# A change to a kernel

A Trainium2 kernel in raw Bass. Each change is traced through the code before it is run; then its result is given, and at the end why.

## The inputs

From the reference program:

~~~python
kernel_name = 'mk_gnn_resnorm_d2_gnn_r32_d7d7f8'
~~~

The reference program's inputs, by name, type and shape:

~~~text
x: float32 [3125, 256]
src: int32 [50000]
dst: int32 [50000]
L0_gnn_W0: float32 [256, 512]
L0_gnn_b0: float32 [256]
L0_gnn_W1: float32 [256, 512]
L0_gnn_b1: float32 [256]
L1_gnn_W_self: float32 [256, 256]
L1_gnn_W_neigh: float32 [256, 256]
~~~

## The kernel

This version passes the check below. Parts that the changes do not touch are left out, as marked.

~~~python
from contextlib import ExitStack
import concourse.bass as bass
from concourse import mybir
N, E, F = 3125, 50000, 256
P = 125
NT = N // P
CH = E // P
PARTS = ((0, 112), (112, P))
BOTH = 16 * len(PARTS)
SLAB = N + 3
G = 4
W = 25
WT = P // W
NW = N // W
QW = 5
QKEY = NT * QW
QN = N // QW
QJ = 2
QS = P
SETS = [(0, 7), (7, 13), (13, 19), (19, 25)]
FILLS = len(SETS)
# ... lines 22 to 31 stand in the diff
YS = 2.0 ** 10
NSC = 8
NST = 16
PC = P + 1
REG = NT * PC
HELD = 8
# ... lines 38 to 40 left out
TINY = 2.0 ** -16
# ... lines 42 to 46 left out
DG = [(0, 9), (9, 17), (17, 25)]
F32, F16, I32, U16 = mybir.dt.float32, mybir.dt.float16, mybir.dt.int32, mybir.dt.uint16
# ... lines 49 to 52 left out
def gnn(nc, x, src, dst, w0, b0, w1, b1, wself, wneigh, out):
    ctx = ExitStack()
    with ctx:
        sem_names = set()
        def sem(name):
            assert name not in sem_names
            sem_names.add(name)
            return ctx.enter_context(nc.semaphore(name))
# ... lines 61 to 85 left out
        xs32 = xs[:, :, :].bitcast(F32)
# ... lines 87 to 89 left out
        hots = [bld(f"hots{i}", [QS, hi - lo, 2, 128], F16) for i, (lo, hi) in enumerate(SETS)]
        jobs = bld("jobs", [QS, QN, 2, 2], F16)
        iota128 = bld("iota128", [QS, 128], F16)
        matched = bld("matched", [1, 1], I32)
        general = Arena(hots_at, hots_at + 2 * NT * 256)
        key_hot = [general(f"key_hot{k}", [P, KEY], F16) for k in range(G)]
        src_hot = [general(f"src_hot{k}", [P, 128], F16) for k in range(G)]
        key_t = general("key_t", [P, CH + G], F32)
        srcp_t = general("srcp_t", [P, CH + G], F32)
# ... lines 99 to 107 stand in the diff
        woff = bld("woff", [P, NW], F32)
        held = [Arena(ct_at + (b * REG + HELD * PC) * 2, ct_at + (b + 1) * REG * 2) for b in range(19, NT)]
        w_t = [held[l]("w_t%d" % l, [128, 4, F], F32) for l in range(2)]
        ws_nat = held[2]("ws_nat", [128, 2, F], F32)
        wn_nat = held[2]("wn_nat", [128, 2, F], F32)
        w_parts = [held[3 + l]("w_parts%d" % l, [128, 2, 2, 2 * F], F16) for l in range(2)]
        onesf = held[5]("onesf", [1, 128], F32)
        identf = held[5]("identf", [128, 128], F32)
        bcol = held[5]("bcol", [128, 2], F32)
        squares = held[5]("squares", [128, 10], F32)
        norms = held[5]("norms", [128, 10], F32)
        stat = held[5]("stat", [128, NST], F32)
        stat_r = held[5]("stat_r", [NST, 2], F32)
        sv = held[5]("sv", [1, 2, NST], F32)
        sparse_sum = held[5]("sparse_sum", [1, 1], F32)
        bound = held[5]("bound", [1, NSC], F32)
        bound2 = held[5]("bound2", [1, NSC], F32)
# ... lines 125 to 130 stand in the diff
        quint = pre("quint", [EG, EWP], F16)
        piece = pre("piece", [EG, 2, EWP], F16)
# ... lines 133 to 141 left out
        onesq = pre("onesq", [P, P], F32)
        ones_h = pre("ones_h", [EG, EG], F16)
        before = pre("before", [EG, EQ, QN], F16)
# ... lines 145 to 147 left out
        pick = pre("pick", [EG, EQ, QN], F16)
        ones_row = pre("ones_row", [1, 128], F16)
        minus_row = pre("minus_row", [1, QN], F16)
        shift128 = pre("shift128", [P, 1], F32)
        row = pre("row", [P, 2, QN], F32)
        held_row = pre("held_row", [P, 2, QN], F32)
        fold = pre("fold", [P, QN], F32)
        row_key = pre("row_key", [P, QN], F32)
        row_src = pre("row_src", [P, QN], F32)
        row_hit = pre("row_hit", [P, QN], F32)
        hits = pre("hits", [P, len(PICKS)], F32)
        wdiag = pre("wdiag", [EG, 2, EQ, EG], F32)
        inc_f = pre("inc_f", [P, CH], F32)
        rev_f = pre("rev_f", [P, CH], F32)
        wcol = pre("wcol", [P, 1], F32)
        cover = pre("cover", [P, CH], F32)
# ... lines 164 to 168 left out
        w_nat = pre("w_nat", [128, 2, 2, 2 * F], F32)
        junk = pre("junk", [128, 2 * F], F32)
# ... lines 171 to 173 left out
        t2 = [lay(f"t2_{i}", [P, F], F32) for i in range(2)]
# ... lines 175 to 204 left out
        pair = [ctx.enter_context(nc.psum_tensor(f"pair{i}", [128, 8, 128], F32)) for i in range(2)]
        both = [t[:, :, :].rearrange("p (b w) c -> p b (w c)", b=2) for t in pair]
        bank = [pair[i // 2][:, 4 * (i % 2):4 * (i % 2) + 4, :].rearrange("p w c -> p (w c)") for i in range(4)]
        bank += [ctx.enter_context(nc.psum_tensor(f"bank{i}", [128, 512], F32)) for i in range(4, 8)]
        tr16 = [bank[4 + i][:, :].bitcast(F16).rearrange("p (k c) -> p k c", c=128) for i in range(2)]
# ... lines 210 to 212 left out
        out3 = [bank[i] for i in (7, 2, 0, 1, 5, 6, 3, 4)]
        const_ready = sem("const_ready")
# ... lines 215 to 221 stand in the diff
        stat_ready, stat_psum, stat_red, stat_row = sem("stat_ready"), sem("stat_psum"), sem("stat_red"), sem("stat_row")
        scale_row, scale_psum, scale_ready = sem("scale_row"), sem("scale_psum"), sem("scale_ready")
        table_ready, act_sums = sem("table_ready"), sem("act_sums")
        before_ready, firsts_b, pick_ready, picked = sem("before_ready"), sem("firsts_b"), sem("pick_ready"), sem("picked")
        firsts_copied = sem("firsts_copied")
        row_copied, cols_ready, cols_copied = sem("row_copied"), sem("cols_ready"), sem("cols_copied")
        squared, rooted = sem("squared"), sem("rooted")
        count_ready, counted, matched_ready = sem("count_ready"), sem("counted"), sem("matched_ready")
        slow_step, win_rows, bound_step = sem("slow_step"), sem("win_rows"), sem("bound_step")
        unscale_ready = sem("unscale_ready")
        win_hot, win_done, win_read = sem("win_hot"), sem("win_done"), sem("win_read")
        slab_ready, tr_zeroed, eye_added, deg_summed = sem("slab_ready"), sem("tr_zeroed"), sem("eye_added"), sem("deg_summed")
        tr_cleared = sem("tr_cleared")
        hot_ready, jobs_done = sem("hot_ready"), sem("jobs_done")
        win_free, tr_done, tr_free = sem("win_free"), sem("tr_done"), [sem("tr_free0"), sem("tr_free1")]
        slab_stored = [sem("slab_stored0"), sem("slab_stored1")]
# ... lines 238 to 257 left out
        dve_step, act_step, pool_step = sem("dve_step"), sem("act_step"), sem("pool_step")
        def halves(i):
# ... lines 260 to 263 left out
            at = (i - 4) * F
# ... lines 265 to 270 left out
        def _(sp):
            def load_edges(j, e, first, more):
                by_row = e.rearrange("(p c) -> p c", c=EQ * P)
                sp.dma_start(edges_i[:, j, 0:EQ * P], by_row).then_inc(first, 16)
                sp.dma_start(edges_i[0:EG - 1, j, EQ * P:EW], by_row[1:EG, 0:P]).then_inc(more, 16)
                sp.dma_start(edges_i[EG - 1:EG, j, EQ * P:EW], by_row[0:1, 0:P]).then_inc(more, 16)
            load_edges(1, dst, dst_loaded, dst_more)
            load_edges(0, src, src_loaded, src_loaded)
            sp.dma_start(w_nat[:, 0], w0.rearrange("(h p) k -> p h k", p=128)).then_inc(w_loaded, 16)
            sp.dma_start(w_nat[:, 1], w1.rearrange("(h p) k -> p h k", p=128)).then_inc(w_loaded, 16)
# ... lines 281 to 386 left out
        def _(pool):
# ... lines 388 to 425 left out
            nc.gpsimd.iota(wcol[:, :], [[0, 1]], base=0, channel_multiplier=1,
                           allow_small_or_imprecise_dtypes=True).then_inc(const_ready, 1)
            pool.wait_ge(const_ready, 9)
# ... lines 429 to 443 left out
            pool.sem_inc(a0_split, 2)
# ... lines 445 to 459 left out
            def y_low(T):
                pool.wait_ge(y_high, T + 1)
                out = part[T % 2]
                nc.gpsimd.tensor_tensor(out[:, F:2 * F], t2[(NT + T) % 2][:, :], out[:, 0:F], ALU.subtract).then_inc(y_ready, 1)
# ... lines 464 to 478 left out
        def _(dve):
# ... lines 480 to 485 left out
            def whole_part(out, given, size, step):
                step(v.tensor_scalar(out, given, 1.0 / size, 0.5 / size - 0.5, ALU.mult, ALU.add))
                step(v.tensor_scalar(out, out, ROUND, -ROUND, ALU.add, ALU.add))
            def noted(ins):
# ... lines 490 to 495 stand in the diff
            dve.wait_ge(win_rows, 2)
# ... lines 497 to 500 left out
            step(v.tensor_scalar(rest[:, :], edges_f[:, 1], 1.0 / QW, 0.5 / QW - 0.5, ALU.mult, ALU.add))
            step(v.tensor_scalar(quint[:, 0:EW], rest[:, :], ROUND, -ROUND, ALU.add, ALU.add))
            v.scalar_tensor_tensor(rest[:, :], quint[:, 0:EW], -float(QW), edges_f[:, 1], ALU.mult, ALU.add).then_inc(pieces_in, 1)
# ... lines 504 to 507 left out
            v.scalar_tensor_tensor(slot_no[:, :], block_no[:, :], float(QW), rest[:, :], ALU.mult, ALU.add).then_inc(pieces_in, 1)
            dve.wait_ge(firsts_copied, 2)
            dve.wait_ge(const_ready, 1)
            for g in range(EQ):
                v.tensor_scalar(pick[:, g, :], firsts[:, :], chunk_no[:, g:g + 1], None, ALU.is_equal).then_inc(pick_ready, 1)
            def unpack(k):
                lo, hi = PICKS[k]
                dve.wait_ge(row_copied, k + 1)
                step(v.scalar_tensor_tensor(held_row[:, :, lo:hi], row[:, :, lo:hi], float(PACK * PACK - PACK), row[:, :, lo:hi],
                                            ALU.is_lt, ALU.mult))
                step(v.tensor_tensor(fold[:, lo:hi], held_row[:, 0, lo:hi], held_row[:, 1, lo:hi], ALU.add))
                step(v.tensor_scalar(row_key[:, lo:hi], fold[:, lo:hi], 1.0 / PACK, -0.49, ALU.mult, ALU.add))
                v.tensor_scalar(row_key[:, lo:hi], row_key[:, lo:hi], ROUND, -ROUND, ALU.add, ALU.add).then_inc(cols_ready, 1)
# ... lines 521 to 526 stand in the diff
                lo, hi = SETS[k]
                n = 2 * (hi - lo)
                if t:
                    dve.wait_ge(win_done, FILLS * (t - 1) + k + 1)
                iota = iota128[:, :].rearrange("p (o a d) -> p o a d", o=1, d=2).broadcast_to([QS, n, 64, 2])
# ... lines 532 to 554 stand in the diff
                step(v.scalar_tensor_tensor(key[:, :, :], hi_f[:, 1], float(NT * W - W), by_chunk[1], ALU.mult, ALU.add))
                step(v.scalar_tensor_tensor(srcp[:, :, :], hi_f[:, 0], -float(P), by_chunk[0], ALU.mult, ALU.add))
                step(v.scalar_tensor_tensor(key[:, :, :], hi_f[:, 0], float(W), key[:, :, :], ALU.mult, ALU.add))
                v.engine_nop().then_inc(edge_keys, 2)
                step(v.tensor_reduce(wlim[:, 1, :], hi_f[:, 1], X, ALU.max))
                step(v.tensor_reduce(wlim[:, 0, :], hi_f[:, 1], X, ALU.min))
                for j in range(2):
                    for g in range(EQ):
                        last = v.tensor_scalar(wdiag[:, j, g, :], identf[0:EG, 0:EG], wlim[:, j, g:g + 1], None, ALU.mult)
                last.then_inc(diag_ready, 1)
# ... lines 565 to 581 left out
                v.tensor_scalar(lim[:, 6:7], lim[:, 5:6], 1.0, None, ALU.max).then_inc(win_lims, 1)
# ... lines 583 to 589 left out
            def bound_rows():
                dve.wait_ge(stat_psum, 1)
                v.tensor_reduce(stat_r[:, 0:1], bank[6][0:NST, 0:128], X, ALU.max).then_inc(stat_red, 1)
                v.tensor_reduce(stat_r[:, 1:2], bank[6][0:NST, 0:128], X, ALU.add).then_inc(stat_red, 1)
            def bounds():
                count = [0]
                def step(ins):
                    count[0] += 1
                    ins.then_inc(bound_step, 1)
                    dve.wait_ge(bound_step, count[0])
                dve.wait_ge(stat_row, 1)
                step(v.tensor_copy(sv[:, :, :], bank[6][0:1, 0:2 * NST].rearrange("p (a b) -> p a b", a=2)))
                step(v.tensor_tensor(bound[:, :], sv[:, 0, 0::2], sv[:, 0, 1::2], ALU.max))
                step(v.tensor_tensor(bound[:, 0:1], bound[:, 0:1], bound[:, 1:2], ALU.max))
                step(v.scalar_tensor_tensor(bound[:, 1:2], bound[:, 0:1], bound[:, 3:4], bound[:, 7:8], ALU.mult, ALU.add))
                step(v.tensor_tensor(bound[:, 7:8], bound[:, 1:2], bound[:, 4:5], ALU.mult))
                step(v.tensor_tensor(sparse_sum[:, :], sv[:, 1, 12:13], sv[:, 1, 13:14], ALU.add))
                step(v.tensor_scalar(bound[:, 2:3], sparse_sum[:, :], 1.43 * F ** 0.5, None, ALU.mult))
                step(v.tensor_scalar(bound[:, 5:6], bound[:, 5:6], 1.0, None, ALU.add))
                step(v.tensor_scalar(bound2[:, :], bound[:, :], 1e-13, None, ALU.max))
                step(v.tensor_scalar(svi[:, 0:NSC], bound2[:, :].bitcast(I32), 0x7F800000, None, ALU.bitwise_and))
# ... lines 611 to 619 stand in the diff
                dve.wait_ge(scale_ready, 1)
                v.tensor_tensor(unscale[:, 0:2], scales[:, NSC:NSC + 2], scales[:, NSC + 3:NSC + 5], ALU.mult
                                ).then_inc(unscale_ready, 1)
                v.tensor_scalar(unscale[:, 2:4], scales[:, NSC + 5:NSC + 7], 1.0 / YS, None, ALU.mult
                                ).then_inc(unscale_ready, 1)
                dve.wait_ge(unscale_ready, 2)
                v.tensor_tensor(unscale[:, 4:6], unscale[:, 0:2], scales[:, 1:NSC:6], ALU.mult).then_inc(unscale_ready, 1)
                v.tensor_tensor(unscale[:, 6:7], unscale[:, 3:4], scales[:, 2:3], ALU.mult).then_inc(unscale_ready, 1)
            def w_low(i):
                dve.wait_ge(w_hi, i + 1)
                hi, lo, w, by = halves(i)
                v.scalar_tensor_tensor(lo, w, by, hi, ALU.mult, ALU.subtract).then_inc(w_split, 1)
# ... lines 632 to 651 left out
                                        ALU.is_equal).then_inc(hot_ready, 1)
# ... lines 653 to 684 stand in the diff
                        own_low(own[1] + 1)
                for g in (1, 3):
                    tr_copy(NT - 1, g)
            with dve.If(total < E):
                general_table()
                clear_tr()
                bound_rows()
                bounds()
                scales_out()
# ... lines 694 to 697 left out
                with dve.Fori(1, NT) as t:
                    for u in range(WT):
                        general_hots(t * WT + u)
                        if u == 1:
                            v.tensor_copy(xstage[:, :], xs32[:, ds(t - 1, 1), :].rearrange("p o f -> p (o f)")).then_inc(own_staged, 1)
# ... lines 703 to 831 left out
        def _(act):
            a = nc.scalar
            act.sem_inc(win_free, 2)
            for free in tr_free:
                act.sem_inc(free, 1)
            def as_float(j, n):
                a.activation(edges_f[:, j], edges_i[:, j], ACT.Copy).then_inc(floats_ready, 1)
# ... lines 839 to 845 left out
            a.activation(firsts[:, 0:4 * P], bank[0][0:EG, 0:4 * P], ACT.Copy).then_inc(firsts_copied, 1)
            a.activation(firsts[:, 4 * P:QN], bank[1][0:EG, 0:P], ACT.Copy).then_inc(firsts_copied, 1)
            act.wait_ge(pieces_in, 2)
# ... lines 849 to 867 stand in the diff
                for g, m in ((1, row_key), (0, row_src)):
                    act.wait_ge(cols_ready, 2 * k + 2 - g)
                    a.activation(jobs[:, lo:hi, g, :], m[:, lo:hi].rearrange("p (w o) -> p w o", o=1).broadcast_to([QS, hi - lo, 2]),
                                 ACT.Copy).then_inc(cols_copied, 1)
            def square_x(c):
                act.wait_ge(x_loaded[c], BOTH)
# ... lines 874 to 880 stand in the diff
                act.wait_ge(wn_loaded, 16)
                act.wait_ge(b_loaded, 16)
# ... lines 883 to 911 stand in the diff
                act.wait_ge(jobs_done, g1 * G + G)
                if u == 0:
                    act.wait_ge(slab_stored[par], (t if par == 0 else t - 1) * (BOTH // 2))
                q = (par + u) % 2
                out0 = slab3[par][:, 0:B0W, u * W:(u + 1) * W]
                out1 = slab3[par][:, B0W:NT, u * W:(u + 1) * W]
                a.activation(out0, bank[2 * q][0:P, 0:B0W * W].rearrange("p (b d) -> p b d", d=W), ACT.Copy)
                a.activation(out1, bank[2 * q + 1][0:P, 0:(NT - B0W) * W].rearrange("p (b d) -> p b d", d=W),
                             ACT.Copy).then_inc(win_free, 1)
# ... lines 921 to 935 stand in the diff
                             tr16[g % 2][0:P, 0:TG[g], 0:PC], ACT.Copy).then_inc(tr_free[g % 2], 1)
            def own_t(t):
                act.wait_ge(own_tp, t + 1)
                a.activation(x_t16[:, 0:2, 0:P], xp, ACT.Copy, scale=scales[:, 0:1]).then_inc(own_tcopied, 1)
            def own_copy(t, par, m):
# ... lines 941 to 943 left out
                a.activation(own[:, par, :], bank[6][0:P, :], ACT.Copy, scale=unscale[0:P, 4:5]).then_inc(own_copied, 1)
            def ready_for_own():
                act.wait_ge(unscale_ready, 4)
                act.sem_inc(own_copied, 1)
                for i in range(2):
                    act.sem_inc(own_stored[i], 16)
            def w_high(i):
                act.wait_ge(eye_added, 2)
# ... lines 952 to 991 stand in the diff
                for u in range(WT):
                    win_copy(0, 0, u)
                ready_for_own()
                for i in range(6):
                    w_high(i)
# ... lines 997 to 1010 left out
                for g in range(4):
# ... lines 1012 to 1028 stand in the diff
                    act.wait_ge(mm_done, i - 1)
                a.activation(tr_sb[i % 2][:, :, 0:P], tp[i % 2], ACT.Copy).then_inc(tp_copied, 1)
# ... lines 1031 to 1033 left out
            def h_high(T):
                act.wait_ge(t2_ready, T + 1)
                part_free(T)
                a.activation(part[T % 2][:, 0:F], t2[T % 2][:, :], ACT.Relu).then_inc(hi_ready, 1)
            def own1_out(T):
# ... lines 1039 to 1042 left out
                a.activation(own_st[:, :], ps[0:P, 0:F], ACT.Copy, scale=unscale[0:P, 1:2]).then_inc(own1_copied, 1)
                a.activation(a1[:, T, 0:F], ps[0:P, F:2 * F], ACT.Copy, scale=unscale[0:P, 5:6]).then_inc(a1_hi, 1)
            def degree(T, k):
                lo, hi = DG[k]
                if T or k:
                    act.wait_ge(deg_summed, len(DG) * T + k)
                a.activation(unread[:, 0:(hi - lo) * P].rearrange("p (b s) -> p b s", s=P), ct[:, lo:hi, T, 0:P], ACT.Copy, accum_out=deg_part[:, T, k:k + 1]).then_inc(deg_summed, 1)
            act.wait_ge(slab_stored[0], BOTH * 13)
            act.wait_ge(slab_stored[1], BOTH * 12)
# ... lines 1052 to 1076 left out
            def dense_out(T):
# ... lines 1078 to 1081 left out
                a.activation(hn[T % 2][:, :], ps[0:P, F:2 * F], ACT.Copy, scale=unscale[0:P, 6:7]).then_inc(hn_ready, 1)
                if T > 1:
                    act.wait_ge(z_stored[T % 2], 16 * (T // 2))
                a.activation(z_st[T % 2][:, :], ps[0:P, 0:F], ACT.Copy, scale=unscale[0:P, 2:3]).then_inc(z_copied, 1)
# ... lines 1086 to 1089 left out
            def y_high_part(T):
                act.wait_ge(normed, T + 1)
                part_free(NT + T)
                a.activation(part[T % 2][:, 0:F], t2[(NT + T) % 2][:, :], ACT.Copy).then_inc(y_high, 1)
            def sp_high_part(T):
                act.wait_ge(sparse_ready, T + 1)
                a.activation(xs[:, T, 0:F], work[T % 2][:, :], ACT.Copy).then_inc(sp_high, 1)
# ... lines 1097 to 1110 left out
                act.wait_ge(var3, T + 1)
                a.activation(sd[T % 2][:, 0:1], mv[T % 2][:, 1:2], ACT.Sqrt, bias=epsb[:, :]).then_inc(sd3, 1)
# ... lines 1113 to 1118 stand in the diff
                    last = mm(out[0:EG, 0:hi - lo], ones_h[:, :], before[:, g, lo:hi], start=g == 0, stop=g == EQ - 1,
                              skip_group_check=True)
                    if g == EQ - 1:
                        last.then_inc(firsts_b, 1)
            def weights_t(l, h):
                for c in range(4):
                    last = nc.tensor.transpose(bank[6 + h][:, c * 128:(c + 1) * 128],
                                               w_nat[:, l, h, c * 128:(c + 1) * 128], identf[:, :])
                last.then_inc(wt_psum, 1)
            pe.wait_ge(w_loaded, 32)
            pe.wait_ge(const_ready, 7)
# ... lines 1130 to 1138 stand in the diff
                            pe.wait_ge(pick_ready, g + 1)
                            pe.wait_ge(pieces_ready, 2)
                        at = (g + blk) * P
                        for n, m in enumerate((quint, piece[:, 0], piece[:, 1])):
# ... lines 1143 to 1156 stand in the diff
                    for g in range(EQ):
                        last = nc.tensor.transpose(b[0:P, g * EG:(g + 1) * EG], m[:, g, :], identf[0:EG, 0:EG])
                last.then_inc(keys_t, 1)
                pe.wait_ge(diag_ready, 1)
                for j in range(2):
                    for g in range(EQ):
                        last = mm(bank[2 + j][0:P, g * EG:(g + 1) * EG], onesq[0:EG, :], wdiag[:, j, g, :],
                                  start=True, stop=True)
                last.then_inc(lims_b, 1)
                pe.wait_ge(win_lims, 1)
                mm(bank[4][0:1, 0:P], lim[:, 2:3], identf[0:P, 0:P], start=True, stop=True)
                mm(bank[4][0:1, 128:128 + P], lim[:, 6:7], identf[0:P, 0:P], start=True, stop=True).then_inc(rows_t, 1)
                pe.wait_ge(table_ready, 1)
            def bounds_t():
                pe.wait_ge(stat_ready, 2)
                pe.wait_ge(act_sums, 1)
                pe.wait_ge(wt_copied, 4)
                nc.tensor.transpose(bank[6][0:NST, 0:128], stat[:, :], identf[:, :]).then_inc(stat_psum, 1)
            def bounds_row():
                pe.wait_ge(stat_red, 2)
                mm(bank[6][0:1, 0:NST], stat_r[:, 0:1], identf[0:NST, 0:NST], start=True, stop=True)
                mm(bank[6][0:1, NST:2 * NST], stat_r[:, 1:2], identf[0:NST, 0:NST], start=True, stop=True).then_inc(stat_row, 1)
            def scales_b():
# ... lines 1180 to 1205 stand in the diff
                g0 = pe.value_load(table[0:1, 1, ds(w, 1)], min_val=0, max_val=NW * CH)
                g1 = pe.value_load(table[0:1, 1, ds(w + 1, 1)], min_val=0, max_val=NW * CH)
# ... lines 1208 to 1211 left out
                with pe.If(g0 + 1 < g1):
# ... lines 1213 to 1216 left out
            def transposes(t, par, g):
                pe.wait_ge(slab_ready, t + 1)
                pe.wait_ge(tr_free[g % 2], 2 * t + g // 2 + 1)
                for i in range(TG[g]):
                    last = nc.tensor.transpose(tr16[g % 2][:, i, 0:P],
                                               slab[par][:, (TG0[g] + i) * P:(TG0[g] + i) * P + 128], ident16[:, 0:P])
                last.then_inc(tr_done, 1)
            def in_parts(out, lhs, w, halves=(0, 1)):
                for h in halves:
                    for k, (pt, q) in enumerate(((0, 0), (0, 1), (1, 0))):
                        last = mm(out, lhs(2 * pt + h), w[:, h, q, :], start=h == 0 and k == 0, stop=h == 1 and k == 2,
                                  skip_group_check=True)
                return last
            def turn(out, parts, done):
                for c in range(4):
                    last = mm(out[:, c, :], parts[:, c * 128:(c + 1) * 128], ident16[:, 0:P], start=True, stop=True)
                last.then_inc(done, 1)
            def own_transposes(t, rows_):
                for h in range(2):
                    last = nc.tensor.transpose(xp[:, h, :], rows_[:, h * 128:(h + 1) * 128], identx[:, :])
                last.then_inc(own_tp, 1)
# ... lines 1238 to 1240 left out
            def own_product(t, h):
# ... lines 1242 to 1245 left out
                last = in_parts(bank[6][0:P, :], lambda k: x_t16[:, k, 0:P], w0_parts, (h,))
                if h == 1:
                    last.then_inc(own_done, 1)
# ... lines 1249 to 1255 stand in the diff
                        for u in range(WT):
# ... lines 1257 to 1260 left out
                                own_staged_transposes(tt - 1)
# ... lines 1262 to 1296 stand in the diff
                    transposes(t - 1, par, 3)
# ... lines 1298 to 1306 stand in the diff
                scales_b()
                windows()
                transposes(NT - 1, 0, 0)
                own_transposes(NT - 1, xs32[:, NT - 1, :])
                transposes(NT - 1, 0, 1)
                transposes(NT - 1, 0, 2)
# ... lines 1313 to 1318 stand in the diff
                k = l * NT + T
                if t0 == 0 and k > 2:
                    pe.wait_ge(t2_ready, k - 2)
                for t in range(t0, t1):
                    lhs = block_of(T, t)
                    ins = mm(agg[k % 3][0:lhs.shape[1], :], lhs, parts[l][:, t, :], start=t == 0, stop=t == NT - 1,
                             skip_group_check=True)
# ... lines 1326 to 1395 left out
            def last_sum(T, b0_, b1_):
# ... lines 1397 to 1400 left out
                for b in range(b0_, b1_):
                    lhs = region[home(T)][:, b * P:b * P + (128 if b < NT - 1 else P)]
                    ins = mm(out3[T % 8][0:lhs.shape[1], :], lhs, xs[:, b, :], start=b == 0, stop=b == NT - 1,
                             skip_group_check=True)
# ... lines 1405 to 1449 left out
~~~

## The check

Each version is built for the chip and then run in the instruction-level simulator with its race detector on. The run must end, and the outputs must be finite and agree with the reference within bounds. A version can fail by a data race, a semaphore race, a deadlock, NaN or inf, wrong values, a read of memory that it has not written, or a refusal by the build. The simulator fills memory that was never written with NaN and refuses most reads of bytes that still belong to an earlier tile. The race detector takes semaphore waits and drains, with what follows from them, as order. Queue order serves between TensorE's matmuls and transposes, except in the row-tile case below; on another engine it does not order a compute instruction's write after an earlier compute instruction's read, whatever the distance. It also counts as data races, when nothing orders them, two engines on one PSUM bank and 32-partition quadrant, reads included; two matmuls from different row tiles of one tiling mode into one bank and quadrant; and two Pool instructions in which different Q7 cores both read or both write the same 16 partitions, the cores being counted from each operand's start partition. A wait on an engine's compute instruction covers its earlier compute instructions. Most reads of SBUF or PSUM bytes last written under another tensor's name are refused, padding included.

## Change 1, to the kernel above

~~~diff
--- before.py
+++ after.py
@@ -22,10 +22,11 @@
 EW = 5 * P
 EWP = EW + 3
 XC = [0, 7, 13, 19, 25]
-PICKS = [(0, 320), (320, QN)]
-OWN = {0: [], 1: [], 2: [], 3: [0], 4: [1], 5: [2], 6: [3, 4], 7: [5], 8: [6, 7], 9: [8], 10: [9, 10],
-       **{t: [t] for t in range(11, NT)}}
+PICKS = [(0, 125), (125, QN)]
+OWN = {0: [], 1: [], 2: [], 3: [], 4: [0], 5: [1], 6: [2], 7: [3, 4], 8: [5], 9: [6, 7], 10: [8], 11: [9, 10], 12: [11],
+       13: [12, 13], **{t: [t] for t in range(14, NT)}}
 PACK = 128
+KEEP = {0: 4, 1: 2, 2: 1}
 KEY = NT * W
 B0W = 13
 EQ, EG = 4, CH // 4
@@ -99,9 +100,11 @@
         table = general("table", [1, 2, 128], I32)
         w0_parts = bld("w0_parts", [128, 2, 2, 2 * F], F16)
         x_t16 = bld("x_t16", [128, 4, 128], F16)
+        w_junk = x_t16[:, :, :].rearrange("p k n -> p (k n)")
         identx = bld("identx", [P, P], F32)
         xstage = bld("xstage", [P, F], F32)
         own = bld("own", [P, 2, 2 * F], F32)
+        x_junk = own[:, :, :].bitcast(F16).rearrange("p a f -> p (a f)")
         slab = [bld(f"slab{i}", [P, SLAB], F16) for i in range(2)]
         slab3 = [t[:, 0:N].rearrange("p (b d) -> p b d", d=P) for t in slab]
         iota16 = bld("iota16", [P, KEY], F16)
@@ -125,6 +128,7 @@
         svi = held[5]("svi", [1, 8], I32)
         sbits = held[5]("sbits", [1, 8], I32)
         srow = held[5]("srow", [1, 2 * NSC], F32)
+        warm = held[5]("warm", [128, 640], F16)
         pre = Arena(ct_at, ct_at + (19 * REG + HELD * PC) * 2)
         edges_i = pre("edges_i", [EG, 2, EW], I32)
         edges_f = pre("edges_f", [EG, 2, EW], F32)
@@ -215,7 +219,7 @@
         src_loaded, dst_loaded, dst_more = sem("src_loaded"), sem("dst_loaded"), sem("dst_more")
         floats_ready, pieces_in, pieces_ready = sem("floats_ready"), sem("pieces_in"), sem("pieces_ready")
         x_loaded, w_loaded, wn_loaded, b_loaded = [sem(f"x_loaded{i}") for i in range(4)], sem("w_loaded"), sem("wn_loaded"), sem("b_loaded")
-        edge_keys, win_lims, lims_rows = sem("edge_keys"), sem("win_lims"), sem("lims_rows")
+        warm_ready, edge_keys, win_lims, lims_rows = sem("warm_ready"), sem("edge_keys"), sem("win_lims"), sem("lims_rows")
         keys_t, lims_b, rows_t = sem("keys_t"), sem("lims_b"), sem("rows_t")
         diag_ready = sem("diag_ready")
         wt_psum, wt_copied = sem("wt_psum"), sem("wt_copied")
@@ -490,6 +494,7 @@
                 done[0] += 1
                 ins.then_inc(dve_step, 1)
                 return done[0]
+            v.memset(warm[:, :], 1.0).then_inc(warm_ready, 1)
             dve.wait_ge(dst_loaded, 16)
             step(v.tensor_copy(ends[:, 0, :], edges_i[:, 1, P - 1:EQ * P:P]))
             whole_part(ends[:, 1, :], ends[:, 0, :], QW, step)
@@ -521,6 +526,8 @@
                 dve.wait_ge(cols_ready, 2 * k + 1)
                 v.scalar_tensor_tensor(row_src[:, lo:hi], row_key[:, lo:hi], -float(PACK), fold[:, lo:hi],
                                        ALU.mult, ALU.add).then_inc(cols_ready, 1)
+            def count(k):
+                lo, hi = PICKS[k]
                 step(v.tensor_scalar(row_hit[:, lo:hi], row_key[:, lo:hi], 1.0, None, ALU.min))
                 v.tensor_reduce(hits[:, k:k + 1], row_hit[:, lo:hi], X, ALU.add).then_inc(count_ready, 1)
             def quick_hots(t, k):
@@ -532,23 +539,36 @@
                 job = jobs[:, NT * t + lo:NT * t + hi].rearrange("p w g (o d) -> p (w g) o d", o=1).broadcast_to([QS, n, 64, 2])
                 v.tensor_tensor(hots[k][:, :, :, :].rearrange("p w g (a d) -> p (w g) a d", d=2), iota, job, ALU.is_equal
                                 ).then_inc(win_hot, 1)
+            def clear_tr():
+                for m in (bank[4], bank[5]):
+                    v.memset(m[:, :].rearrange("p (k c) -> p k c", c=64)[:, :, P // 2:64], 0.0).then_inc(tr_cleared, 1)
             unpack(0)
-            unpack(1)
             dve.wait_ge(const_ready, NCONST)
             dve.wait_ge(cols_copied, 2)
-            for k in range(FILLS - 1):
-                quick_hots(0, k)
+            quick_hots(0, 0)
+            quick_hots(0, 1)
+            clear_tr()
+            dve.wait_ge(cols_ready, 2)
+            count(0)
+            quick_hots(0, 2)
+            quick_hots(0, 3)
+            unpack(1)
+            dve.wait_ge(cols_ready, 4)
+            count(1)
+            quick_hots(1, 0)
+            quick_hots(1, 1)
             dve.wait_ge(counted, 1)
-            v.tensor_copy(matched[:, :], bank[1][0:1, 0:1]).then_inc(matched_ready, 1)
-            dve.wait_ge(cols_copied, 4)
-            quick_hots(0, FILLS - 1)
+            v.tensor_copy(matched[:, :], bank[5][0:1, 0:1]).then_inc(matched_ready, 1)
+            quick_hots(1, 2)
+            quick_hots(1, 3)
             def general_table():
                 count = [0]
                 def step(ins):
                     count[0] += 1
                     ins.then_inc(slow_step, 1)
                     dve.wait_ge(slow_step, count[0])
-                dve.wait_ge(win_hot, FILLS)
+                dve.wait_ge(win_hot, 2 * FILLS)
+                dve.wait_ge(win_done, FILLS)
                 by_chunk = [edges_f[:, j, 0:EQ * P].rearrange("p (g q) -> p g q", g=EQ) for j in range(2)]
                 whole_part(hi_f[:, 1], by_chunk[1], W, step)
                 whole_part(hi_f[:, 0], by_chunk[0], P, step)
@@ -611,9 +631,6 @@
                 step(v.tensor_scalar(sbits[:, 0:NSC], svi[:, 0:NSC], -1.0, float(268 << 23), ALU.mult, ALU.add))
                 step(v.tensor_copy(srow[:, 0:NSC], sbits[:, 0:NSC].bitcast(F32)))
                 v.tensor_scalar(srow[:, NSC:2 * NSC], svi[:, 0:NSC].bitcast(F32), 2.0 ** -14, None, ALU.mult).then_inc(scale_row, 1)
-            def clear_tr():
-                for b in (bank[4], bank[5]):
-                    v.memset(b[:, :], 0.0).then_inc(tr_cleared, 1)
             def scales_out():
                 dve.wait_ge(scale_psum, 1)
                 v.tensor_copy(scales[:, :], bank[6][:, 32:32 + 2 * NSC]).then_inc(scale_ready, 1)
@@ -653,32 +670,31 @@
             dve.wait_ge(matched_ready, 1)
             total = dve.value_load(matched[0:1, 0:1], min_val=0, max_val=E)
             with dve.If(total > E - 1):
-                quick_hots(1, 0)
-                clear_tr()
-                for k in range(1, FILLS):
-                    quick_hots(1, k)
-                bound_rows()
                 for t in range(1, NT):
                     more, own = t + 1 < NT, OWN[t]
                     if more:
                         quick_hots(t + 1, 0)
-                    if t == 1:
-                        bounds()
+                    if t == 3:
+                        dve.wait_ge(cols_copied, 4)
+                        scales_out()
                     tr_copy(t - 1, 1)
-                    if 1 < t < 5:
-                        w_low(2 * t - 4)
+                    if 2 < t < 6:
+                        w_low(2 * t - 6)
                     if more:
                         quick_hots(t + 1, 1)
-                    if t == 1:
-                        scales_out()
-                    if 1 < t < 5:
-                        w_low(2 * t - 3)
                     if t == 2:
+                        bound_rows()
+                    if 2 < t < 6:
+                        w_low(2 * t - 5)
+                    if t == 3:
                         own_low(0)
                     if own and own[0] + 1 < NT:
                         own_low(own[0] + 1)
                     if more:
                         quick_hots(t + 1, 2)
+                    if t == 2:
+                        bounds()
+                    if more:
                         quick_hots(t + 1, 3)
                     tr_copy(t - 1, 3)
                     if len(own) > 1:
@@ -849,19 +865,16 @@
             a.activation(piece[:, 1, 0:EW], row_no[:, :], ACT.Copy, scale=1.0 / PACK ** 2).then_inc(pieces_ready, 1)
             act.wait_ge(pieces_in, 3)
             a.activation(piece[:, 0, 0:EW], slot_no[:, :], ACT.Copy, scale=1.0 / PACK).then_inc(pieces_ready, 1)
-            act.wait_ge(w_loaded, 32)
-            act.wait_ge(const_ready, 11)
-            for l in range(2):
-                for h in range(2):
-                    at = 6 + 2 * l + h
-                    a.activation(junk[:, :], w_nat[:, l, h, :], ACT.Abs, accum_out=stat[:, at:at + 1]
-                                 ).then_inc(act_step, 1)
-                    act.wait_ge(act_step, 2 * l + h + 1)
-            act.sem_inc(act_sums, 1)
+            def weights_out(l, h):
+                act.wait_ge(wt_psum, 2 * l + h + 1)
+                b = bank[6 + h]
+                a.activation(w_t[l][:, :, h * 128:(h + 1) * 128],
+                             b[:, :].rearrange("p (c o) -> p c o", c=4), ACT.Copy).then_inc(wt_copied, 1)
             def slots_out(k):
                 lo, hi = PICKS[k]
                 act.wait_ge(picked, k + 1)
-                a.activation(row[:, :, lo:hi], both[1 - k][0:P, :, 0:hi - lo],
+                given = both[1][0:P, :, 0:hi - lo] if k else bank[4][0:P, 0:2 * hi].rearrange("p (b w) -> p b w", b=2)
+                a.activation(row[:, :, lo:hi], given,
                              ACT.Relu, bias=shift128[:, :], scale=float(PACK ** 2)).then_inc(row_copied, 1)
             def jobs_out(k):
                 lo, hi = PICKS[k]
@@ -874,7 +887,7 @@
                 if c:
                     act.wait_ge(squared, c)
                 n = (XC[c + 1] - XC[c]) * F
-                a.activation(slab[1][:, 0:n], xs32[:, XC[c]:XC[c + 1], :].rearrange("p t f -> p (t f)"), ACT.Square, scale=TINY,
+                a.activation(x_junk[:, 0:n], xs32[:, XC[c]:XC[c + 1], :].rearrange("p t f -> p (t f)"), ACT.Square, scale=TINY,
                              accum_out=squares[0:P, c:c + 1]).then_inc(squared, 1)
             def square_weights():
                 act.wait_ge(eye_added, 2)
@@ -883,29 +896,45 @@
                 for k, (m, n) in enumerate(((ws_nat[:, :, :].rearrange("p c f -> p (c f)"), 2 * F),
                                             (wn_nat[:, :, :].rearrange("p c f -> p (c f)"), 2 * F), (bcol[:, :], 2))):
                     act.wait_ge(squared, 4 + k)
-                    a.activation(junk[:, 0:n], m, ACT.Square, scale=TINY, accum_out=squares[:, 4 + 2 * k:5 + 2 * k]).then_inc(squared, 1)
+                    a.activation(w_junk[:, 0:n], m, ACT.Square, scale=TINY, accum_out=squares[:, 4 + 2 * k:5 + 2 * k]).then_inc(squared, 1)
             def roots():
                 act.wait_ge(squared, 7)
                 a.activation(norms[:, :], squares[:, :], ACT.Sqrt).then_inc(rooted, 1)
                 act.wait_ge(rooted, 1)
                 a.activation(stat[:, 0:4], norms[:, 0:4], ACT.Copy, scale=1.0 / TINY).then_inc(stat_ready, 1)
                 a.activation(stat[:, 10:16], norms[:, 4:10], ACT.Copy, scale=1.0 / TINY).then_inc(stat_ready, 1)
-            def weights_out(l, h):
-                act.wait_ge(wt_psum, 2 * l + h + 1)
-                b = bank[6 + h]
-                a.activation(w_t[l][:, :, h * 128:(h + 1) * 128],
-                             b[:, :].rearrange("p (c o) -> p c o", c=4), ACT.Copy).then_inc(wt_copied, 1)
+            def quick_copy(t, f):
+                act.wait_ge(win_done, FILLS * t + f + 1)
+                if f == 0 and t > 1:
+                    act.wait_ge(slab_stored[t % 2], BOTH * (t // 2))
+                lo, hi = SETS[f]
+                n = hi - lo
+                a.activation(slab3[t % 2][:, :, lo * QW:hi * QW].rearrange("p b (w d) -> p b w d", d=QW),
+                             pair[f % 2][0:P, 0:n, 0:QKEY].rearrange("p w (b d) -> p b w d", d=QW),
+                             ACT.Copy).then_inc(slab_ready if f == FILLS - 1 else win_read, 1)
+            weights_out(0, 0)
+            weights_out(0, 1)
+            act.wait_ge(w_loaded, 32)
+            act.wait_ge(const_ready, 11)
+            for l in range(2):
+                for h in range(2):
+                    at = 6 + 2 * l + h
+                    a.activation(junk[:, :], w_nat[:, l, h, :], ACT.Abs, accum_out=stat[:, at:at + 1]
+                                 ).then_inc(act_step, 1)
+                    act.wait_ge(act_step, 2 * l + h + 1)
+            act.sem_inc(act_sums, 1)
             slots_out(0)
             jobs_out(0)
+            act.wait_ge(const_ready, 11)
+            square_x(0)
             slots_out(1)
+            quick_copy(0, 0)
+            quick_copy(0, 1)
+            weights_out(1, 0)
+            weights_out(1, 1)
+            quick_copy(0, 2)
+            square_x(1)
             jobs_out(1)
-            for l in range(2):
-                for h in range(2):
-                    weights_out(l, h)
-            act.wait_ge(act_step, 4)
-            act.wait_ge(const_ready, 17)
-            square_x(0)
-            square_x(1)
             def win_copy(t, par, u):
                 w = t * WT + u
                 g1 = act.value_load(table[0:1, 1, ds(w + 1, 1)], min_val=0, max_val=NW * CH)
@@ -921,15 +950,6 @@
                 if u == WT - 1:
                     act.wait_ge(win_free, w + 3)
                     act.sem_inc(slab_ready, 1)
-            def quick_copy(t, f):
-                act.wait_ge(win_done, FILLS * t + f + 1)
-                if f == 0 and t > 1:
-                    act.wait_ge(slab_stored[t % 2], BOTH * (t // 2))
-                lo, hi = SETS[f]
-                n = hi - lo
-                a.activation(slab3[t % 2][:, :, lo * QW:hi * QW].rearrange("p b (w d) -> p b w d", d=QW),
-                             pair[f % 2][0:P, 0:n, 0:QKEY].rearrange("p w (b d) -> p b w d", d=QW),
-                             ACT.Copy).then_inc(slab_ready if f == FILLS - 1 else win_read, 1)
             def tr_copy(t, g):
                 act.wait_ge(tr_done, 4 * t + g + 1)
                 a.activation(ct[:, TG0[g]:TG0[g] + TG[g], ds(t, 1), :].rearrange("p b o s -> p (b o) s"),
@@ -952,40 +972,40 @@
                 hi, _, w, by = halves(i)
                 a.activation(hi, w, ACT.Copy, scale=by).then_inc(w_hi, 1)
             def quick_copies():
-                quick_copy(0, 0)
+                quick_copy(0, FILLS - 1)
                 square_x(2)
-                quick_copy(0, 1)
-                square_x(3)
-                quick_copy(0, 2)
-                square_weights()
-                roots()
-                quick_copy(0, 3)
                 for t in range(1, NT):
                     if t == HELD:
                         act.wait_ge(w_stored, 32)
                     own = OWN[t]
                     quick_copy(t, 0)
                     tr_copy(t - 1, 0)
-                    if t == 2:
+                    if t == 1:
+                        square_x(3)
+                    quick_copy(t, 1)
+                    if t == 1:
+                        square_weights()
+                    if t == 3:
                         ready_for_own()
                         w_high(0)
                         w_high(1)
-                    quick_copy(t, 1)
                     if own:
                         own_copy(own[0], own[0] % 2, own[0] // 2)
-                    if t == 2:
+                    if t == 3:
                         own_t(0)
                     if own and own[0] + 1 < NT:
                         own_t(own[0] + 1)
                     quick_copy(t, 2)
                     tr_copy(t - 1, 2)
+                    if t == 1:
+                        roots()
                     quick_copy(t, 3)
                     if len(own) > 1:
                         own_copy(own[1], own[1] % 2, own[1] // 2)
                         own_t(own[1] + 1)
-                    if 1 < t < 4:
-                        w_high(2 * t - 2)
-                        w_high(2 * t - 1)
+                    if 2 < t < 5:
+                        w_high(2 * t - 4)
+                        w_high(2 * t - 3)
                 for g in (0, 2):
                     tr_copy(NT - 1, g)
             def copies():
@@ -1012,17 +1032,18 @@
                     tr_copy(NT - 1, g)
             act.wait_ge(matched_ready, 1)
             total = act.value_load(matched[0:1, 0:1], min_val=0, max_val=E)
-            with act.If(total > E - 1):
-                quick_copies()
             with act.If(total < E):
                 square_x(2)
                 square_x(3)
                 square_weights()
                 roots()
+                act.wait_ge(win_read, FILLS - 1)
                 act.wait_ge(table_ready, 1)
                 copies()
                 own_t(NT - 1)
                 own_copy(NT - 1, 0, NT // 2)
+            with act.If(total > E - 1):
+                quick_copies()
             def tr_out(i):
                 act.wait_ge(tp_done, i + 1)
                 if i > 1:
@@ -1113,6 +1134,11 @@
         @block.tensor
         def _(pe):
             mm = nc.tensor.matmul
+            def keep_clock(b, n):
+                for _i in range(n):
+                    mm(b[:, :], warm[:, 0:128], warm[:, 128:640], start=True, stop=True, skip_group_check=True)
+            pe.wait_ge(warm_ready, 1)
+            keep_clock(bank[3], 14)
             for g in range(EQ):
                 pe.wait_ge(before_ready, g + 1)
                 for out, lo, hi in ((bank[0], 0, 4 * P), (bank[1], 4 * P, QN)):
@@ -1130,9 +1156,11 @@
             weights_t(0, 0)
             weights_t(0, 1)
             pe.wait_ge(firsts_copied, 2)
+            pe.wait_ge(const_ready, 5)
+            keep_clock(bank[3], 6)
             for k, (lo, hi) in enumerate(PICKS):
                 for blk in range(2):
-                    out = both[1 - k][:, blk, 0:hi - lo]
+                    out = both[1][:, blk, 0:hi - lo] if k else bank[4][:, blk * hi:(blk + 1) * hi]
                     mm(out, ones_row[:, :], minus_row[:, lo:hi], start=True, stop=False, skip_group_check=True)
                     for g in range(EQ):
                         if k == 0 and blk == 0:
@@ -1143,14 +1171,35 @@
                             last = mm(out, m[:, at:at + 128], pick[:, g, lo:hi],
                                       start=False, stop=g == EQ - 1 and n == 2, skip_group_check=True)
                 last.then_inc(picked, 1)
+            def fill(t, f):
+                n = FILLS * t + f
+                pe.wait_ge(win_hot, n + 1)
+                if n == 1:
+                    pe.wait_ge(row_copied, 2)
+                if n >= 2:
+                    t2, f2 = divmod(n - 2, FILLS)
+                    if f2 == FILLS - 1:
+                        pe.wait_ge(slab_ready, t2 + 1)
+                    else:
+                        pe.wait_ge(win_read, (FILLS - 1) * t2 + f2 + 1)
+                for u in range(SETS[f][1] - SETS[f][0]):
+                    last = mm(pair[f % 2][:, u, 0:QKEY], hots[f][:, u, 0, :], hots[f][:, u, 1, 1:QKEY + 1], start=True, stop=True,
+                              skip_group_check=True)
+                last.then_inc(win_done, 1)
+            fill(0, 0)
+            for h in range(2):
+                pe.wait_ge(wt_copied, h + 1)
+                weights_t(1, h)
+            for f in range(1, FILLS):
+                fill(0, f)
+                if f == 1:
+                    pe.wait_ge(wt_copied, 4)
+                keep_clock(bank[7], KEEP[0])
             pe.wait_ge(count_ready, 2)
             pe.wait_ge(const_ready, NCONST)
             for k in range(2):
-                last = mm(bank[1][0:1, 0:1], hits[:, k:k + 1], onesq[:, 0:1], start=k == 0, stop=k == 1)
+                last = mm(bank[5][0:1, 0:1], hits[:, k:k + 1], onesq[:, 0:1], start=k == 0, stop=k == 1)
             last.then_inc(counted, 1)
-            for h in range(2):
-                pe.wait_ge(wt_copied, h + 1)
-                weights_t(1, h)
             def general_table():
                 pe.wait_ge(edge_keys, 2)
                 for j, (m, b) in enumerate(((srcp, bank[0]), (key, bank[1]))):
@@ -1180,26 +1229,12 @@
                 pe.wait_ge(scale_row, 1)
                 mm(bank[6][:, 32:32 + 2 * NSC], onesf[:, :], srow[:, :], start=True, stop=True).then_inc(scale_psum, 1)
             pe.wait_ge(matched_ready, 1)
-            pe.wait_ge(cols_copied, 4)
             pe.sem_inc(jobs_done, G)
             def job(q, k, start, stop):
                 pe_kw = dict(start=start, stop=stop, skip_group_check=True)
                 mm(bank[2 * q][0:P, 0:B0W * W], src_hot[k][:, 0:P], key_hot[k][:, 0:B0W * W], **pe_kw)
                 mm(bank[2 * q + 1][0:P, 0:(NT - B0W) * W], src_hot[k][:, 0:P], key_hot[k][:, B0W * W:KEY], **pe_kw
                    ).then_inc(jobs_done, 1)
-            def fill(t, f):
-                n = FILLS * t + f
-                pe.wait_ge(win_hot, n + 1)
-                if n >= 2:
-                    t2, f2 = divmod(n - 2, FILLS)
-                    if f2 == FILLS - 1:
-                        pe.wait_ge(slab_ready, t2 + 1)
-                    else:
-                        pe.wait_ge(win_read, (FILLS - 1) * t2 + f2 + 1)
-                for u in range(SETS[f][1] - SETS[f][0]):
-                    last = mm(pair[f % 2][:, u, 0:QKEY], hots[f][:, u, 0, :], hots[f][:, u, 1, 1:QKEY + 1], start=True, stop=True,
-                              skip_group_check=True)
-                last.then_inc(win_done, 1)
             def window(t, par, u):
                 w = t * WT + u
                 q = (par + u) % 2
@@ -1249,7 +1284,7 @@
             def windows():
                 for u in range(WT):
                     window(0, 0, u)
-                pe.wait_ge(tr_cleared, 2)
+                pe.wait_ge(tr_cleared, 4)
                 with pe.Fori(0, NT // 2) as m:
                     t = m * 2 + 1
                     for par, tt in ((1, t), (0, t + 1)):
@@ -1262,35 +1297,41 @@
                             if u >= 3:
                                 own_product(tt - 1, u - 3)
             def fills():
-                for f in range(FILLS):
-                    fill(0, f)
                 pe.wait_ge(tr_cleared, 2)
                 for t in range(1, NT):
                     par = (t - 1) % 2
                     own = OWN[t]
                     fill(t, 0)
-                    if t == 2:
+                    if t == 3:
                         scales_b()
+                    if t in KEEP:
+                        keep_clock(bank[7], KEEP[t])
                     if own:
                         own_product(own[0], 0)
                     transposes(t - 1, par, 0)
+                    if t == 2:
+                        bounds_t()
                     fill(t, 1)
+                    if t in KEEP:
+                        keep_clock(bank[7], KEEP[t])
                     transposes(t - 1, par, 1)
-                    if t == 1:
-                        bounds_t()
                     if own:
                         own_product(own[0], 1)
-                    if t == 2:
+                    if t == 3:
                         own_transposes(0, xs32[:, 0, :])
                     if own and own[0] + 1 < NT:
                         own_transposes(own[0] + 1, xs32[:, own[0] + 1, :])
                     fill(t, 2)
+                    if t in KEEP:
+                        keep_clock(bank[7], KEEP[t])
                     transposes(t - 1, par, 2)
+                    if t == 2:
+                        bounds_row()
                     if len(own) > 1:
                         own_product(own[1], 0)
                     fill(t, 3)
-                    if t == 1:
-                        bounds_row()
+                    if t in KEEP:
+                        keep_clock(bank[7], KEEP[t])
                     if len(own) > 1:
                         own_product(own[1], 1)
                         own_transposes(own[1] + 1, xs32[:, own[1] + 1, :])
@@ -1298,9 +1339,8 @@
                 for g in range(4):
                     transposes(NT - 1, 0, g)
             total = pe.value_load(matched[0:1, 0:1], min_val=0, max_val=E)
-            with pe.If(total > E - 1):
-                fills()
             with pe.If(total < E):
+                pe.wait_ge(win_read, FILLS - 1)
                 general_table()
                 bounds_t()
                 bounds_row()
@@ -1313,6 +1353,8 @@
                 transposes(NT - 1, 0, 3)
                 own_product(NT - 1, 0)
                 own_product(NT - 1, 1)
+            with pe.If(total > E - 1):
+                fills()
             def block_of(T, t):
                 return region[T][:, t * PC:t * PC + (128 if t < NT - 1 else P)]
             def aggregate(l, T, t0, t1):
~~~

### Trace

1. Hunks in diff order.
- PICKS becomes (0,125),(125,625); OWN starts at t=4; KEEP is added.
- `w_junk` views x_t16, `x_junk` views own as F16, and `warm` joins held[5]; semaphore warm_ready is added.
- DVE: the warm memset comes first; `count(k)` is split from `unpack`; clear_tr is narrowed and moved early; quick_hots(1,*) leave the branch; matched is read from bank[5]; bounds and scales run a step or two later.
- ACT: weights_out, slots_out, quick_copy(0,0..2) and square_x are reordered; the const_ready 17 wait becomes 11; the branches swap.
- PE: keep_clock is added on bank[3] and bank[7]; pick 0 goes to bank[4]; fill(0,*) leaves the branch; `counted` goes to bank[5]; the wait on cols_copied 4 is removed; tr_cleared 4 is used in the general path.

2. Are the new operands legal and in space? held[5] has (25-8)*126*2 = 4284 bytes. Its old contents come to 512+512+8+40+40+64+8+128+4+32*4+64 = 1508 before each tensor is rounded up to 32 bytes, and warm adds 1280, giving 2788. It fits. keep_clock multiplies warm[:,0:128] by warm[:,128:640], both F16, into 512 fp32 columns, which is one bank. The Trainium skill's PSUM page limits a matmul output to one bank. `v.memset(warm...)` increments warm_ready and PE waits for it.

3. Pick 0 in bank[4]. blk 0 uses columns 0..124 and blk 1 uses 125..249. The blk 1 start clears the bits of the whole bank, as the PSUM page says. Does that break blk 0? Its group has already stopped, so its data stays. ACT reads `bank[4][0:P, 0:250]` after picked 1. Pick 1 has 500 columns in each of banks 2 and 3, within 512. The earlier keep_clock on bank[3] is TensorE too and comes before it in the queue; `start=True` then overwrites.

4. clear_tr against bank[4] and bank[5]. DVE clears after cols_copied 2, which is jobs_out(0) on ACT, after slots_out(0) read bank[4]. The view has 8 groups of 64 fp32 words, and words 62..63 are F16 columns 124..127. tr_copy reads columns 0..125 and transposes write 0..124, so column 125 comes from the memset or from the transpose's odd tail; both are zero. Bank[5]: `counted` waits count_ready 2, issued on DVE after clear_tr, so it is ordered. DVE reads bank[5][0:1,0:1] after counted 1, and PE waits matched_ready before any transpose into bank[5].

5. Start-up cycle of waits. PE: picks, fill(0,0) (win_hot 1), weights_t(1,0..1) after wt_copied 1 and 2, then fill(0,1) (win_hot 2, row_copied 2), then wt_copied 4. ACT: weights_out(0,*), slots_out(0), jobs_out(0), square_x(0), slots_out(1), quick_copy(0,0) (win_done 1), quick_copy(0,1) (win_done 2), weights_out(1,*). Everything before wt_copied 4 is met by fill(0,1). fill(0,2) needs win_read 1 and fill(0,3) win_read 2, both already given. DVE: unpack(0), cols_copied 2, hots(0,0..1), clear, count(0), hots(0,2..3), unpack(1) (row_copied 2), count(1), hots(1,0) (win_done 1), hots(1,1) (win_done 2), counted. PE reaches counted with win_hot 4 and count_ready 2. No cycle closes.

6. Are jobs written before they are used? jobs 0..124 cover t=0..4. hots(4,3) uses up to 124. hots(5,0) is issued at t=4, after `dve.wait_ge(cols_copied, 4)` at t=3. Ordered.

7. Banks under the early fills. fill(0,0) writes pair[0], whose firsts were read before firsts_copied 2. fill(0,1) writes pair[1], which slots_out(1) read; `if n == 1: pe.wait_ge(row_copied, 2)` closes it. keep_clock on bank[7] starts after wt_copied 4, and its last use is at t=2, before own_transposes(0) at t=3, so wherever xp lies the last write precedes it on PE.

8. Does removing PE's cols_copied 4 let tr_copy overwrite row_key and row_src in `pre`? The ct writes of t=0 need tr_done, so slab_ready 1, so quick_copy(0,3). That follows jobs_out(1) in ACT's stream, and a wait on an engine's compute instruction covers its earlier compute instructions. DVE's own reads precede matched_ready. square_weights no longer writes junk, which lies in `pre` and would now fall after the first ct writes.

9. Junk views. own as F16 has 2*512*2 = 2048 elements per partition, and a square takes at most 7*256 = 1792. x_t16 gives 512 = 2*F. The later ACT writers, own_copy and own_t, come after roots' wait on squared 7. DVE's half of x_t16 follows own_t. Names are the same tensors.

10. const_ready 17 dropped to 11 ahead of square_x(0). The 17 could have guarded slab[1], no longer the junk target, or a clear of squares. The clear of squares is in omitted lines. Later ACT work is covered anyway, because DVE waits NCONST before quick_hots and so before win_done. Only square_x(0), writing squares[:,0:1], rests on those unseen lines.

11. Shifted stages. PE t=2: bounds_t waits stat_ready 2 from ACT roots at t=1. DVE bound_rows at t=2 waits stat_psum, and bounds_row after transposes(1,·,2) waits stat_red 2. That transpose needs tr_free[0] = 2+1+1 = 4: the initial 1 plus copies (0,0), (0,2), (1,0), all available. bounds follows hots(3,2), which needs win_done 11, and PE gives that before bounds_row. At t=3 scales_b waits scale_row; DVE reaches scales_out after hots(4,0), which needs win_done 13 from fill(3,0), issued before scales_b. ACT ready_for_own then gets unscale_ready 4. w_high, w_low and the first own all move one step later together, so their relative order is kept.

12. OWN. The list runs 0;1;2;3,4;5;6,7;8;9,10;11;12,13;14..24 without a gap. At t=7, own_transposes(4) then (5); at t=13, (13) then (14); at t=24 nothing follows. Held regions are overwritten at ct step 8: transposes(8) need slab_ready 9, after ACT's w_stored 32 at t=8. The last w_low is at t=5, and warm's last reader is at t=2.

13. General path. DVE waits win_done 4 before the overlaid arena; PE and ACT wait win_read 3 before reusing pair[0] and slab[0]. The uncopied fill(0,3) in pair[1] has only PE writes after it. The branch swap keeps each engine's choice exclusive.

14. Weighing: no printed line gives a fault. The riskiest new access is fill(0,1) into pair[1] while pick rows are read; `pe.wait_ge(row_copied, 2)` closes it. The remaining doubt is a possible race on squares behind const_ready 11. The forecast is a pass.

Verdict before the run: it passes the check (chance of passing: 79 in 100).

### Result

The version passed the check. It also gave the right result on a Trainium2 chip.

## Why change 1 passed

A near version failed with a data race:

~~~text
RaceCondition: Single-core race (core 0)
WRITE(ct_49) without proper synchronization with prior op READ(warm_138) which is PE instruction #229, but this WRITE is only synchronized with PE instructions through #222.
Prior Instruction I-8830 :  PE Matmult out=[dt.float32@bank7_set:[[512, 128], [1, 512]]] in=[dt.float16@warm_138_set+128:[[640, 128], [1, 512]], dt.float16@warm_138_set:[[640, 128], [1, 128]]] start_tensor_calc=True stop_tensor_calc=True tile_size=(128, 128) tile_position=(0, 0) 
[cut]
~~~

From that version to this one:

~~~diff
--- before.py
+++ after.py
@@ -129,4 +129,5 @@
         sbits = held[5]("sbits", [1, 8], I32)
         srow = held[5]("srow", [1, 2 * NSC], F32)
+        warm = held[5]("warm", [128, 640], F16)
         pre = Arena(ct_at, ct_at + (19 * REG + HELD * PC) * 2)
         edges_i = pre("edges_i", [EG, 2, EW], I32)
@@ -160,5 +161,4 @@
         row_hit = pre("row_hit", [P, QN], F32)
         hits = pre("hits", [P, len(PICKS)], F32)
-        warm = pre("warm", [128, 640], F16)
         wdiag = pre("wdiag", [EG, 2, EQ, EG], F32)
         inc_f = pre("inc_f", [P, CH], F32)
~~~

The riskiest place is the storage of `warm`, because PE goes on reading it during the first two `fills` trips while `tr_copy` fills `ct`. Both arenas alias `ct`: `pre` covers all of blocks 0 to 18, while each `held` arena starts at element `b * REG + HELD * PC` of a block `b` from 19 to 24, so only `ct` steps 8 and later reach it.

The line that keeps this right is `warm = held[5]("warm", [128, 640], F16)`. The last `keep_clock` comes after `fill(2, 3)`. No copy before `tr_copy(8, g)` can reach it, and those wait `tr_done` at `4 * t + g + 1`, at least 33. PE issues those transposes long after the last `keep_clock`, and a wait on an engine's compute instruction covers its earlier compute instructions; that rule comes from the check's statement.

The near version differs only in placing `warm` in `pre`, which `ct` writes may reach from step 0 on, while `keep_clock` still reads `warm`. The message names a write of `ct_49`, ordered only through PE #222, against a `keep_clock` read of `warm_138` into bank 7, #229. The writer is likely `tr_copy(1, 1)`: a count of PE's matmuls and transposes on the quick path puts #222 at the end of `transposes(1, par, 1)` and #229 at the `keep_clock` after `fill(2, 2)`, if the unprinted `TG` gives its first two groups 13 blocks. Its `tr_done` wait covers those transposes but not the six matmuls of that fill and the `keep_clock` behind them.

The trace in hindsight. The forecast was right. Step 12 decided it: held regions are overwritten at ct step 8 and "warm's last reader is at t=2". It leaves out the `tr_done` wait that carries this order to the copying engine, and step 14 ranks `fill(0,1)` in pair[1] as riskiest instead.

Step 10 rests on left-out constant lines; the run reported no race on `squares` at `const_ready` 11, though those lines stay unseen. Step 9 leans on the left-out body of `own_low`. Step 13 concerns the general path; nothing printed says that a run took it.

To carry over. When added matmuls keep reading a constant placed in memory shared with a later tensor, find the last such read and the first overwriting step, then check that the overwriter's semaphore wait covers that read.
